# A change to a kernel

A Trainium2 kernel in raw Bass. Each change is traced through the code before it is run; then its result is given, and at the end why.

## The inputs

From the reference program:

~~~python
kernel_name = 'mk_flamingo_gated_d1_seqx_r4_e6f380'
~~~

The reference program's inputs, by name, type and shape:

~~~text
x: float32 [8, 512, 256]
ctx_1024: float32 [8, 512, 256]
g_xattn: float32 [1]
g_ffn: float32 [1]
L0_xattn_igate_w: float32 [8, 768]
L0_xattn_igate_b: float32 [8]
L0_xattn_fgate_w: float32 [8, 768]
L0_xattn_fgate_b: float32 [8]
L0_xattn_ln_scale: float32 [256]
L0_ffn_w1: float32 [8, 704, 256]
L0_ffn_w2: float32 [8, 256, 704]
L0_ffn_w3: float32 [8, 704, 256]
L0_ffn_new_w1: float32 [1, 704, 256]
L0_ffn_new_w2: float32 [1, 256, 704]
L0_ffn_new_w3: float32 [1, 704, 256]
L0_ffn_gate_weight: float32 [8, 256]
L0_ffn_new_gate_weight: float32 [1, 256]
L0_ffn_gate_bias: float32 [1]
~~~

## The kernel

This version passes the check below. Parts that the changes do not touch are left out, as marked.

~~~python
from collections import namedtuple
from contextlib import ExitStack
import concourse.bass as bass
from concourse import mybir
ALU = mybir.AluOpType
ACT = mybir.ActivationFunctionType
AX = mybir.AxisListType
F32 = mybir.dt.float32
BF16 = mybir.dt.bfloat16
I32 = mybir.dt.int32
U32 = mybir.dt.uint32
P = 128
NB, S, D, NH = 8, 512, 256, 8
DH = D // NH
DV = DH + 1
NC = S // P
NT = NB * NC
BH = NB * NH
TOK = NB * S
NE, HID, TOPK = 9, 704, 2
KD = D // P
HG = 4
NM = 6
HREM = HID - 5 * P
W13 = KD * 2 * HID
W2C = NM * D
WE = W13 + W2C
WALL = NE * WE
WCH = WALL // NT
SLOT = 256
SIZE = (512, 256, 128, 64)
CAP = (9, 9, 9, 10)
NL = len(SIZE)
BASE = tuple(sum(s * c for s, c in zip(SIZE[:l], CAP[:l])) for l in range(NL))
FIRST = tuple(sum(CAP[:l]) for l in range(NL))
CUTS = (-SIZE[0],) + SIZE[1:] + tuple(-s for s in SIZE[:-1])
NSET = sum(CAP)
# ... lines 38 to 44 stand in the diff
NEG = -1e30
def build(nc, x, kv, wgate, fib, lnrow, gsc, wroute, rbias, wts, out):
    with ExitStack() as ctx:
        def sb(name, shape, dt=F32):
            return ctx.enter_context(nc.sbuf_tensor(name, shape, dt))
        def sem(name):
            return ctx.enter_context(nc.semaphore(name))
# ... lines 52 to 56 left out
        y_d = dram("y_d", [TOK, YW], F32)
        bank = ctx.enter_context(nc.psum_tensor("bank", [P, 8, 512], F32))
# ... lines 59 to 62 left out
        identf = sb("identf", [P, P]); identb = sb("identb", [P, P], BF16)
# ... lines 64 to 70 left out
        wr = sb("wr", [P, KD, NE]); rb = sb("rb", [P, NE])
# ... lines 72 to 76 left out
        yT = [sb(f"yT{w}", [P, KD, P]) for w in range(2)]; lg = sb("lg", [P, NT, NE])
        attn_ctx = ExitStack()
        def attn(name, shape, dt=F32):
            return attn_ctx.enter_context(nc.sbuf_tensor(name, shape, dt))
# ... lines 81 to 89 left out
        def late(name, shape, dt=F32):
            return late_ctx.enter_context(nc.sbuf_tensor(name, shape, dt))
# ... lines 92 to 100 left out
        def early(name, shape, dt=F32):
            return early_ctx.enter_context(nc.sbuf_tensor(name, shape, dt))
# ... lines 103 to 112 left out
        s_iota = sem("s_iota"); s_const = sem("s_const"); s_small = sem("s_small"); s_tanh = sem("s_tanh")
        s_set = sem("s_set"); s_set1 = sem("s_set1"); s_wz = sem("s_wz"); s_mz = sem("s_mz"); s_sel = sem("s_sel"); s_wwin = sem("s_wwin"); s_lsg = sem("s_lsg")
        a_x = [sem(f"a_x{n}") for n in range(NB)]; a_k = [sem(f"a_k{n}") for n in range(NB)]
        a_st = sem("a_st"); a_mv = sem("a_mv"); a_lv = sem("a_lv"); a_rs = sem("a_rs"); a_q = sem("a_q")
        a_tr = sem("a_tr"); a_qt = sem("a_qt"); a_gp = sem("a_gp")
        g_act = sem("g_act"); g_pl = sem("g_pl"); g_dve = sem("g_dve"); g_am = sem("g_am"); g_col = sem("g_col")
        g_dec = sem("g_dec"); g_e = sem("g_e"); s_dec = sem("s_dec"); g_cols = sem("g_cols")
        b_kv = [sem(f"b_kv{w}") for w in range(2)]
        b_am = [sem(f"b_am{w}") for w in range(2)]; b_e = [sem(f"b_e{w}") for w in range(2)]; b_qe = sem("b_qe")
        b_dl = sem("b_dl"); b_s = sem("b_s"); b_D = sem("b_D"); b_C = sem("b_C")
        b_kw = sem("b_kw"); b_uz = sem("b_uz"); b_st = sem("b_st")
        b_h = sem("b_h"); b_n = sem("b_n"); b_ho = sem("b_ho")
        b_Ch = sem("b_Ch"); b_Cl = sem("b_Cl"); b_vh = sem("b_vh"); b_vl = sem("b_vl")
        w_in = [sem(f"w_in{w}") for w in range(2)]; w_hi = sem("w_hi"); w_lo = sem("w_lo")
        w_out = [sem(f"w_out{w}") for w in range(2)]
        c_x = [sem(f"c_x{w}") for w in range(2)]; c_st2 = sem("c_st2"); c_mv2 = sem("c_mv2"); c_st3 = sem("c_st3"); c_mv3 = sem("c_mv3")
        c_nb = sem("c_nb"); c_lv = sem("c_lv"); c_rs = sem("c_rs"); c_xa = sem("c_xa"); c_xn = sem("c_xn"); c_x2 = sem("c_x2"); c_y = sem("c_y"); c_yT = sem("c_yT"); c_yc = sem("c_yc")
        c_lp = sem("c_lp"); c_lg = sem("c_lg"); c_x2o = [sem(f"c_x2o{c}") for c in range(NC)]; c_yo = [sem(f"c_yo{c}") for c in range(NC)]
        s_pace = sem("s_pace")
        def fence(eng):
            eng.sem_inc(s_pace, 1)
        def ge(eng, sem, val):
            if isinstance(val, int):
                if val > 0:
                    eng.wait_ge(sem, val)
                return
            eng.wait_ge(sem, val)
            if eng.engine in (nc.sync.engine, nc.gpsimd.engine):
                fence(eng)
# ... lines 142 to 242 left out
        GATES = bank[:, 4, :]
# ... lines 244 to 246 left out
        def a_pe_gates(pe, p):
            pair = (ORDER[2 * p], ORDER[2 * p + 1])
            def tiles4(row, src, k, stop):
                for first, col0 in ((0, BH), (BH, 2 * BH)):
                    for n in pair:
                        o = col0 - n % 4 * NH
                        q = first + n // 4 * 32
                        mm = nc.tensor.matmul(GATES[q:q + 32, :], wwin[:, row, o:o + 32], src[:, n, :, k * P:(k + 1) * P],
# ... lines 255 to 261 left out
            for k in range(KD):
                mm = tiles4(k, qT, k, p == NB // 2 - 1 and k == KD - 1)
            mm.then_inc(a_gp, 1)
        def a_pe_turn(pe, i):
            for v in range(2):
                ge(pe, a_q, i * NC + (2 * v + 2))
                ge(pe, a_qt, i * 2 + (v - 3))
                for j in range(2):
                    for k in range(KD):
                        mm = nc.tensor.transpose(bank[:, 2 * (i % 2) + v, (2 * j + k) * P:(2 * j + k + 1) * P],
# ... lines 272 to 300 left out
        def g_pe_all(pe):
            pe.wait_ge(g_act, 7)
            for k, src in enumerate((gw, gn)):
                for c in range(NC):
                    mm = nc.tensor.transpose(bank[:, 2 + k, c * BH:(c + 1) * BH], src[:, c * P:(c + 1) * P],
# ... lines 306 to 368 left out
        UO = 2 * P
        LG0 = 2 * P
# ... lines 371 to 408 left out
        def w_pool(pool, n):
# ... lines 410 to 413 left out
            for i in range(3):
                cols = slice(i * third, (i + 1) * third)
                ins = nc.gpsimd.tensor_tensor(whl[w][:, 1, cols], wst[w][:, cols], whl[w][:, 0, cols], ALU.subtract)
            ins.then_inc(w_lo, 1)
        def b_s_pe(pe, t):
# ... lines 419 to 421 left out
            for g in range(2):
                for j in range(HG):
                    rows = slice(DH * j, DH * (j + 1))
                    mm = nc.tensor.matmul(bank[:, 4 + j, g * P:(g + 1) * P], kT[rows, b, c, g * P:(g + 1) * P],
                                          qT[rows, b, c, g * P:(g + 1) * P], start=True, stop=True)
            if t and c:
                u = t - 1
                ge(pe, b_kw, states(u) + 1)
                for g in range(2):
                    for j in range(HG):
                        hd = g * HG + j
                        mm = nc.tensor.matmul(bank[DH * j:DH * (j + 1), 4 + g, UO + DV * j:UO + DV * (j + 1)],
# ... lines 434 to 447 left out
        def b_pv_pe(pe, t):
# ... lines 449 to 458 left out
            for g in range(2):
# ... lines 460 to 467 left out
                for j in range(HG):
                    mm = nc.tensor.matmul(hp[:, g, j, :], Cl[k][:, j * P:(j + 1) * P], vp[t % 2][:, 0, g * HG + j, :],
# ... lines 470 to 490 left out
        def b_kw_pool(pool, t):
            b, c = t // NC, t % NC
            if c < NC - 1:
# ... lines 494 to 496 left out
                nc.gpsimd.tensor_tensor(kw[t % 2][:, :].rearrange("p (h e) -> p h e", e=DH), vk,
                                        col[:, t, 0:NH].unsqueeze(2).to_broadcast([P, NH, DH]), ALU.mult).then_inc(b_kw, 1)
        def b_qe_pool(pool, t):
            b, c = t // NC, t % NC
            if c:
                ge(pool, b_e[b % 2], 16 * HG * (b // 2 + 1))
                ge(pool, b_h, t - 1)
                nc.gpsimd.tensor_tensor(qE[t % 2][:, :].rearrange("p (g s) -> p g s", g=2),
                                        qT[:, b, c, :].rearrange("p (g s) -> p g s", g=2),
                                        EB[b % 2][:, :, c * P:(c + 1) * P], ALU.mult).then_inc(b_qe, 1)
        def b_c_dve(dve, t):
            for g in range(2):
# ... lines 509 to 513 left out
                nc.vector.scalar_tensor_tensor(by4(Cm[t % 2][g][:, :]), bank[:, 4:8, g * P:(g + 1) * P], SCALE,
                                               by4(Dm[t % 2][g][:, :]), ALU.mult, ALU.mult).then_inc(b_C, 1)
# ... lines 516 to 521 left out
        def b_st_dve(dve, t):
            V = nc.vector
            b, c = t // NC, t % NC
            if c < NC - 1:
# ... lines 526 to 528 left out
                if c == 0:
                    V.tensor_copy(St[0][:, :, :], ub).then_inc(b_st, 1)
                else:
                    if t == 1:
                        ge(dve, s_dec, 16 * HG)
                    for g in range(2):
                        ins = V.scalar_tensor_tensor(St[c % 2][:, g, :], St[1 - c % 2][:, g, :], dec[:, b, g, c:c + 1],
                                                     ub[:, g, :], ALU.mult, ALU.add)
                    ins.then_inc(b_st, 1)
        def b_h_dve(dve, t):
# ... lines 539 to 545 left out
            V.scalar_tensor_tensor(byg(n2[:, :]), x, N_EPS, byg(n1[:, :]), ALU.add, ALU.max).then_inc(b_n, 1)
            ge(dve, b_n, t * 3 + 2)
            V.reciprocal(n3[:, :], n2[:, :]).then_inc(b_n, 1)
            ge(dve, b_n, t * 3 + 3)
            ge(dve, c_xn, t - 3)
            V.tensor_tensor(h[:, c, :].rearrange("p (g h e) -> p g h e", g=2, e=DH), hp[:, :, :, 0:DH],
                            byg(n3[:, :]).unsqueeze(3).to_broadcast([P, 2, HG, DH]), ALU.mult).then_inc(b_ho, 1)
# ... lines 553 to 578 left out
        def c_nb_dve(dve, t):
# ... lines 580 to 586 left out
            nc.vector.scalar_tensor_tensor(nb[:, r, lo:hi], mv[:, r, lo:hi, 0], -1.0, rs[:, r, lo:hi], ALU.mult, ALU.mult).then_inc(c_nb, 1)
        def c_hn_act(act, t):
# ... lines 589 to 592 left out
            nc.scalar.activation(x2[:, c, :], h[:, c, :], ACT.Identity, bias=nb[:, c, 0:1], scale=rs[:, c, 0:1]).then_inc(c_xn, 1)
        def c_y_act(act, t):
# ... lines 595 to 599 left out
            nc.scalar.activation(y[:, c, :], x2[:, c, :], ACT.Identity, bias=nb[:, r, 1:2], scale=rs[:, r, 1:2]).then_inc(c_y, 1)
        def c_rs_act(act, t):
# ... lines 602 to 604 left out
            ge(act, c_mv3, t - 1)
            ge(act, c_xn, t - 3)
            ge(act, c_y, t - 5)
# ... lines 608 to 621 stand in the diff
            ge(pool, c_xn, t + 1)
            G.tensor_tensor(x2[:, c, :], x2[:, c, :], lsg[:, :], ALU.mult).then_inc(c_xa, 1)
            ge(pool, c_xa, t + 1)
            ge(pool, c_x[b % 2], 16 * (b // 2) + 16)
# ... lines 626 to 641 stand in the diff
            if 0 <= t < NT:
                b_pv_pe(pe, t)
            if 1 <= t + 2 < NT:
# ... lines 645 to 655 stand in the diff
                c_y_act(act, t - 3)
            if 1 <= t + 2 < NT:
# ... lines 658 to 664 stand in the diff
            if 0 <= t < NT + 2:
                c_rs_act(act, t)
            if t in PIECE:
# ... lines 668 to 674 left out
        def slot_dve(dve, t):
# ... lines 676 to 680 left out
                c_stx_dve(dve, t - 2)
            if 0 <= t + 1 < NT - 1:
# ... lines 683 to 688 stand in the diff
                b_cl_dve(dve, t + 2)
        def slot_pool(pool, t):
# ... lines 691 to 712 left out
            if 0 <= t - 4 < NT:
                c_y_store(sp, t - 4)
# ... lines 715 to 721 stand in the diff
        ends4 = sb("ends4", [P, NL, NE]); beg4 = sb("beg4", [P, NL, NE]); thr = sb("thr", [P, NL - 1, NE]); jmp = sb("jmp", [P, NL - 1, NE])
        off = sb("off", [P, NE]); setp = sb("setp", [P, 1]); held = sb("held", [P, NL, NE]); sid = sb("sid", [P, 1])
        sdg = sb("sdg", [P, NSET], BF16); past = sb("past", [P, NL - 1, NE, NT])
        pk = sb("pk", [P, 2, NE, NT]); pk1 = sb("pk1", [P, 2, NT]); pki = sb("pki", [P, 2, NT], I32)
        qki = sb("qki", [P, 2, NT], I32); qk = sb("qk", [P, 2, NT]); rk = sb("rk", [P, 2, NT])
        eoff = sb("eoff", [1, NSET], I32)
        rkb = sb("rkb", [P, 2, NT], BF16); qkb = sb("qkb", [P, 2, NT], BF16)
# ... lines 729 to 735 stand in the diff
        PARTS = ((0, NT - 8), (NT - 8, NT))
        NTOP = 13
        def r_score_dve(dve, i):
            V = nc.vector
            a, z = PARTS[i]
            dve.wait_ge(c_lg, z // NC)
            V.tensor_tensor(zr[:, a:z, :], lg[:, a:z, :], rb[:, :].unsqueeze(1).to_broadcast([P, z - a, NE]), ALU.add).then_inc(r_act, 1)
        def r_score_act(act, i):
# ... lines 744 to 773 stand in the diff
            def step(ins):
                n[0] += 1
# ... lines 776 to 793 stand in the diff
            step(V.tensor_tensor(Cx[:, :, :].rearrange("p e t -> p (e t)"), Ci[:, :, :].rearrange("p e t -> p (e t)"), totp,
                                 ALU.subtract))
            first = Cx[:, :, 0]
            V.scalar_tensor_tensor(nei[:, :], Ci[:, :, NT - 1], 63.0, first, ALU.add, ALU.subtract)
            step(V.tensor_tensor(pos[:, :, :].rearrange("p e t -> p (e t)"), bank[:, 0, 0:NE * NT],
                                 Cx[:, :, :].rearrange("p e t -> p (e t)"), ALU.add))
# ... lines 800 to 809 left out
            V.scalar_tensor_tensor(held[:, :, :], ends4[:, :, :], setp[:, 0:1], turn[:, :, :], ALU.is_le, ALU.mult)
            step(V.tensor_tensor(past[:, :, :, :], pos[:, :, :].unsqueeze(1).to_broadcast([P, NL - 1, NE, NT]),
                                 thr[:, :, :].unsqueeze(3).to_broadcast([P, NL - 1, NE, NT]), ALU.is_ge))
            V.tensor_tensor(jmp[:, :, :], beg4[:, 1:, :], ends4[:, 0:NL - 1, :], ALU.subtract)
            V.tensor_tensor(off[:, :], beg4[:, 0, :], first, ALU.subtract)
            step(V.tensor_reduce(sid[:, :], held[:, :, :].rearrange("p l e -> p (l e)"), AX.X, ALU.add))
# ... lines 816 to 826 stand in the diff
            step(V.tensor_copy(qkb[:, :, :], qki[:, :, :]))
            step(V.scalar_tensor_tensor(rkb[:, :, :], qk[:, :, :], -float(P), pk1[:, :, :], ALU.mult, ALU.add))
            for w in range(2):
# ... lines 830 to 838 stand in the diff
            V = nc.vector
            w, t0 = i % 2, i * NC
            ge(dve, r_qv, i - 1)
            V.tensor_tensor(Qe[w][:, :, :, :], rowjb[:, 0:NQ].unsqueeze(1).unsqueeze(1).to_broadcast([P, 2, NC, NQ]),
                            qkb[:, :, t0:t0 + NC].unsqueeze(3).to_broadcast([P, 2, NC, NQ]), ALU.is_equal).then_inc(r_Q, 1)
            ge(dve, r_mm, i - 1)
            V.tensor_tensor(R_[w][:, :, :, :], rowjb[:, :].unsqueeze(1).unsqueeze(1).to_broadcast([P, 2, NC, P]),
                            rkb[:, :, t0:t0 + NC].unsqueeze(3).to_broadcast([P, 2, NC, P]), ALU.is_equal).then_inc(r_R, 1)
        def r_onehot_act(act, i):
# ... lines 848 to 852 left out
            for t in range(NC):
                ins = nc.scalar.activation(Qv[w][:, :, t, 1, :], Qe[w][:, :, t, :], ACT.Copy, scale=float(t0 + t))
            ins.then_inc(r_qv, 1)
        def r_onehot_pe(pe, i):
# ... lines 857 to 859 left out
            for k in range(2):
                for t in range(NC):
                    mm = nc.tensor.matmul(bank[:, 2, 0:2 * NQ], R_[w][:, k, t, :], Qv[w][:, k, t, :, :].rearrange("p v q -> p (v q)"),
                                          start=(i == 0 and k == 0 and t == 0), stop=(i == NB - 1 and k == 1 and t == NC - 1))
            mm.then_inc(r_mm, 1)
        def r_tab_dve(dve):
            V = nc.vector
            dve.wait_ge(r_mm, NB)
            V.tensor_copy(tB[:, :], bank[:, 2, 0:NQ]).then_inc(r_tab, 1)
# ... lines 869 to 883 stand in the diff
                col = (BASE[l] + SIZE[l] * i) // P
                least = l == NL - 1
                for half in range(max(SIZE[l] // SLOT, 1)):
                    pn = min(SIZE[l], P)
                    tiles = [(NQ + i // 2 if least and i % 2 else col + 2 * half + j, 0, pn) for j in range(max(min(SIZE[l], SLOT) // P, 1))]
# ... lines 889 to 892 left out
        SL = slots()
        NS, LAG = len(SL), 6
        last = {sl.set: s for s, sl in enumerate(SL)}
        small = lambda s: SL[s].n < P
        done = lambda s: SL[s].n0 + len(SL[s].groups)
        landed = lambda s, w=None: sum(16 * len(SL[u].tiles) for u in range(s + 1) if w in (None, u % 3))
        turned = lambda s: [u for u in ([], [2, 3])[s] if u < NS] if s < 2 else [u for u in (s + 2,) if u < NS]
        SM = P // 2
        w13 = [sb(f"w13_{w}", [P, 2, W13], BF16) for w in range(W3)]
        w2_ = [sb(f"w2_{w}", [P, 2, W2C], BF16) for w in range(W3)]
        xg = [sb(f"xg{w}", [P, 2, YW]) for w in range(3)]
        xh = [sb(f"xh{w}", [P, KD, SLOT], BF16) for w in range(2)]
        xl = [sb(f"xl{w}", [P, KD, SLOT], BF16) for w in range(2)]
        hh = [sb(f"hh{w}", [P, NM, SLOT], BF16) for w in range(2)]
# ... lines 907 to 919 stand in the diff
            if n >= W3:
                ge(sp, f_l1, done(last[n - W3]))
            sp.dma_start(w13[n % W3][:, :, :], w_d[:, :, bass.ds(e, W13)]).then_inc(f_w1[n % W3], 16)
        def f_w2_sync(sp, n):
            e = sp.value_load(eoff[0:1, KIND[n]:KIND[n] + 1], min_val=0, max_val=(NE - 1) * WE)
            if n >= W3:
                ge(sp, f_y, last[n - W3] + 1)
            sp.dma_start(w2_[n % W3][:, :, :], w_d[:, :, bass.ds(e + W13, W2C)]).then_inc(f_w2[n % W3], 16)
        def f_gather(pool, s):
            ge(pool, f_T, s - 2)
            ge(pool, f_cwt, s - 2)
            for j, (c, a, z) in enumerate(SL[s].tiles):
                nc.gpsimd.indirect_dma_start(xg[s % 3][a:z, j, :], None, y_d,
# ... lines 933 to 940 stand in the diff
        XT = lambda w: bank[:, w, :].rearrange("p (k t) -> p k t", k=KD)
        def f_T_pe(pe, s):
# ... lines 943 to 945 left out
            for j, (c, a, z) in enumerate(SL[s].tiles):
                for k in range(KD):
                    mm = nc.tensor.transpose(XT(w)[:, k, j * P:j * P + z - a], xg[s % 3][a:z, j, k * P:(k + 1) * P], identf[a:z, a:z])
            mm.then_inc(f_T, 1)
        def products(dst, pairs):
            for n, (l, r) in enumerate(pairs):
                mm = nc.tensor.matmul(dst, l, r, start=(n == 0), stop=(n == len(pairs) - 1))
            return mm
        def f_l1_pe(pe, s):
            sl, w = SL[s], s % 2
            N = sl.n
            wt = w13[sl.set % W3]
# ... lines 958 to 960 left out
            for g, group in enumerate(sl.groups):
                n = sl.n0 + g
                ge(pe, f_hf, n - 3)
                for i, m in enumerate(group):
                    for q in range(2 if m < NM - 1 else 1):
                        pairs = []
                        for k in range(KD):
                            c0 = k * 2 * HID + (2 * m + q) * P
                            H_, L_ = wt[:, 0, c0:c0 + P], wt[:, 1, c0:c0 + P]
                            pairs += [(H_, xh[w][:, k, 0:N]), (H_, xl[w][:, k, 0:N]), (L_, xh[w][:, k, 0:N])]
                        o = (3 * q + i) * SM if small(s) else q * SLOT
                        mm = products(bank[:, 2 + n % 4, o:o + N], pairs)
                mm.then_inc(f_l1, 1)
        def f_l2_pe(pe, s):
            sl, w = SL[s], s % 2
            wt = w2_[sl.set % W3]
            ge(pe, f_w2[sl.set % W3], (sl.set // W3) * 16 + 16)
            ge(pe, f_hh, done(s))
            ge(pe, f_hl, done(s))
            ge(pe, f_res, s - 1)
            for j in range(len(sl.tiles)):
                pairs = []
                toks = slice(j * P, j * P + min(P, sl.n))
                for m in range(NM):
                    c0 = m * D
                    hi = hh[w][:, m, toks]
                    pairs += [(hi, 0, c0), (hi, 1, c0)]
                    if m < NM - 1:
                        pairs.append((hl_[w][:, m, toks], 0, c0))
                if small(s):
                    for n, (l, v, c0) in enumerate(pairs):
                        for u in range(2):
                            mm = nc.tensor.matmul(bank[u * SM:(u + 1) * SM, 6 + w, 0:P], l, wt[:, v, c0 + u * P:c0 + (u + 1) * P],
# ... lines 994 to 1000 stand in the diff
            if s:
                ge(act, f_l1, done(s - 2) if s > 1 else 0)
            nc.scalar.copy(xh[w][:, :, 0:N], XT(w)[:, :, 0:N]).then_inc(f_xh, 1)
        def f_x_dve(dve, s):
            V = nc.vector
            w, N, nj = s % 2, SL[s].n, len(SL[s].tiles)
            a, z = SL[s].tiles[0][1:]
# ... lines 1008 to 1014 stand in the diff
                ge(dve, f_l1, done(s - 2))
            V.tensor_tensor(xl[w][:, :, 0:N], XT(w)[:, :, 0:N], xh[w][:, :, 0:N], ALU.subtract).then_inc(f_xl, 1)
        by3 = lambda t: t.rearrange("p (m t) -> p m t", t=SM)
        def f_h_act(act, s):
            sl, w = SL[s], s % 2
            N = sl.n
            def hi(g):
# ... lines 1022 to 1026 left out
                if not small(s):
                    K, m = (P if group[0] < NM - 1 else HREM), group[0]
                    ins = nc.scalar.copy(hh[w][0:K, m, 0:N], t[0:K, 0:N])
                elif g == 0:
                    ins = nc.scalar.copy(hh[w][:, 0:3, 0:N], by3(t[:, 0:3 * SM]))
                else:
                    nc.scalar.copy(hh[w][:, 3:5, 0:N], by3(t[:, 0:2 * SM]))
                    ins = nc.scalar.copy(hh[w][0:HREM, 5, 0:N], t[0:HREM, 2 * SM:3 * SM])
                ins.then_inc(f_hh, 1)
            for g, group in enumerate(sl.groups):
                n = sl.n0 + g
                K, W = (P, 3 * SM) if small(s) else ((P if group[0] < NM - 1 else HREM), N)
                ge(act, f_l1, n + 1)
                ge(act, f_hf, n - 1)
                nc.scalar.activation(sg[n % 2][0:K, 0:W], bank[0:K, 2 + n % 4, 0:W], ACT.Silu).then_inc(f_sg, 1)
# ... lines 1042 to 1044 left out
        def f_h_dve(dve, s):
            V = nc.vector
            sl, w = SL[s], s % 2
            N, nj = sl.n, len(sl.tiles)
            a, z = sl.tiles[0][1:]
            def lo(g):
# ... lines 1051 to 1055 left out
                last5 = lambda c: V.tensor_tensor(hh[w][HREM:P, 5, 0:N], t[0:HREM, c:c + N], hh[w][0:HREM, 5, 0:N], ALU.subtract)
                if small(s):
                    if g == 0:
                        ins = V.tensor_tensor(hl_[w][:, 0:3, 0:N], by3(t[:, 0:3 * SM]), hh[w][:, 0:3, 0:N], ALU.subtract)
                    else:
                        V.tensor_tensor(hl_[w][:, 3:5, 0:N], by3(t[:, 0:2 * SM]), hh[w][:, 3:5, 0:N], ALU.subtract)
                        ins = last5(2 * SM)
                elif group[0] < NM - 1:
                    m = group[0]
                    ins = V.tensor_tensor(hl_[w][:, m, 0:N], t[:, 0:N], hh[w][:, m, 0:N], ALU.subtract)
                else:
                    ins = last5(0)
                ins.then_inc(f_hl, 1)
            ge(dve, f_cwt, s + 1)
# ... lines 1070 to 1078 stand in the diff
                b, t, u = bank[:, 2 + n % 4, :], hf[n % 3], sg[n % 2]
                ge(dve, f_sg, n + 1)
                ge(dve, f_hl, n - 2)
                ge(dve, f_hh, n - 2)
                if small(s):
                    W = (3 if g == 0 else 2) * SM
                    ins = V.tensor_tensor(t[:, 0:W], u[:, 0:W], b[:, 3 * SM:3 * SM + W], ALU.mult)
                    if g:
                        ins = V.tensor_tensor(t[0:HREM, W:W + SM], u[0:HREM, W:W + SM], b[HREM:P, W:W + SM], ALU.mult)
                elif group[0] < NM - 1:
                    ins = V.tensor_tensor(t[:, 0:N], u[:, 0:N], b[:, SLOT:SLOT + N], ALU.mult)
                else:
                    ins = V.tensor_tensor(t[0:HREM, 0:N], u[0:HREM, 0:N], b[HREM:P, 0:N], ALU.mult)
                ins.then_inc(f_hf, 1)
                if g:
                    lo(g - 1)
            lo(len(sl.groups) - 1)
# ... lines 1096 to 1102 stand in the diff
                for u in range(2):
                    half = slice(u * SM, (u + 1) * SM)
                    ins = nc.vector.tensor_scalar(res[s % 3][a:z, 0, u * P:(u + 1) * P], bank[half, 6 + w, 0:P], cws[w][half, 0:1], None,
# ... lines 1106 to 1114 stand in the diff
            a_x_sync(sp, ORDER[0])
            a_x_sync(sp, ORDER[1])
            sp.dma_start(wg[:, :, :], wgate).then_inc(s_small, 16)
# ... lines 1118 to 1120 left out
            sp.dma_start(wr[:, :, :], wroute).then_inc(s_small, 16)
# ... lines 1122 to 1130 left out
            sp.dma_start(vb[0][:, :, :], v_v[:, 0:NC, D:D + NH * DV]).then_inc(b_kv[0], 16)
# ... lines 1132 to 1137 left out
            g_e_sync(sp)
            b_e_sync(sp, 0)
            for t in range(NT + 4):
# ... lines 1141 to 1150 stand in the diff
                f_w2_sync(sp, n)
            for n in range(W3, NSET + 1):
                if n < NSET:
# ... lines 1154 to 1157 left out
        def _(act):
# ... lines 1159 to 1169 left out
            b_vh_act(act, 0)
            w_hi_act(act, 2)
            w_store(act, 1)
# ... lines 1173 to 1182 stand in the diff
            f_x_act(act, 1)
            for s in range(NS):
                f_h_act(act, s)
# ... lines 1186 to 1188 left out
        def _(dve):
# ... lines 1190 to 1193 left out
            for n in range(NB):
                a_qn_dve(dve, n)
                if n < NB - 2:
                    a_stats_dve(dve, n + 2)
            lsg_dve(dve)
# ... lines 1199 to 1207 stand in the diff
            f_x_dve(dve, 1)
            for s in range(NS):
# ... lines 1210 to 1217 stand in the diff
            consts_pool(pool)
            sets_pool(pool)
# ... lines 1220 to 1225 left out
            b_kw_pool(pool, 0)
            for n in range(2, NAHEAD):
# ... lines 1228 to 1240 stand in the diff
        @block.tensor
        def _(pe):
            pe.wait_ge(s_const, NCONST)
            a_pe_bias(pe)
            for p in range(NB // 2):
# ... lines 1246 to 1253 left out
            pe.wait_ge(r_mb, 1)
            mb = Mb[:, :, :].rearrange("p e t -> p (e t)")
            nc.tensor.matmul(bank[:, 0, 0:NE * NT], upperb[:, :], mb, start=True, stop=True).then_inc(r_rk, 1)
            nc.tensor.matmul(bank[:, 1, 0:NE * NT], onesb[:, :], mb, start=True, stop=True).then_inc(r_rk, 1)
            pe.wait_ge(r_dg, 1)
            nc.tensor.matmul(bank[:, 4, 0:NSET], onesb[:, :], sdg[:, :], start=True, stop=True).then_inc(r_id, 1)
            for i in range(NB):
                r_onehot_pe(pe, i)
            for i in range(14):
                nc.tensor.matmul(bank[:, 5, :], identb[:, :], maskb[:, :].unsqueeze(1).to_broadcast([P, HG, P]),
                                 start=True, stop=True)
            f_T_pe(pe, 0)
            f_T_pe(pe, 1)
            for s in range(NS):
# ... lines 1268 to 1275 stand in the diff
    import numpy as np
    a = {k: np.asarray(v) for k, v in i.items()}
    x = a['x'].reshape(TOK, D)
    ctx = a['ctx_1024'].reshape(NT, P, D)
    kT = ctx.transpose(0, 2, 1).reshape(NT, KD, P, P).transpose(0, 2, 1, 3).reshape(NT, P, D)
# ... lines 1281 to 1317 left out
~~~

## The check

Each version is built for the chip and then run in the instruction-level simulator with its race detector on. The run must end, and the outputs must be finite and agree with the reference within bounds. A version can fail by a data race, a semaphore race, a deadlock, NaN or inf, wrong values, a read of memory that it has not written, or a refusal by the build. The simulator fills memory that was never written with NaN and refuses most reads of bytes that still belong to an earlier tile.

## Change 1, to the kernel above

~~~diff
--- before.py
+++ after.py
@@ -38,7 +38,7 @@
 NQ = sum(s * c for s, c in zip(SIZE, CAP)) // P
 W3 = 3
 NAHEAD = 3
-YW = D + 16
+YW = D + 2 * NE
 SKIP = 8192.0
 LN_EPS, N_EPS, TOP_EPS = 1e-5, 1e-6, 1e-20
 SCALE = float(1.0 / DH ** 0.5)
@@ -608,14 +608,18 @@
             nc.scalar.activation(lv[:, r, lo:hi], mv[:, r, lo:hi, 1], ACT.Ln, bias=eps_c[:, 0:1]).then_inc(c_lv, 1)
             ge(act, c_lv, t + 1)
             nc.scalar.activation(rs[:, r, lo:hi], lv[:, r, lo:hi], ACT.Exp, scale=-0.5).then_inc(c_rs, 1)
+        def turned_y(t):
+            return bank[:, 3 if t < NT - NC else 4 + t % NC, 0:KD * P]
+        def logits(b, c=0, n=NC):
+            first = (LG0 if b < NB - 1 else 0) + c * NE
+            return bank[:, 3 if b < NB - 1 else 0, first:first + n * NE]
         def c_yc_act(act, t):
             ge(act, c_yT, t + 1)
             ge(act, c_lp, t - 1)
-            nc.scalar.copy(yT[t % 2][:, :, :].rearrange("p k t -> p (k t)"), bank[:, 3, 0:KD * P]).then_inc(c_yc, 1)
+            nc.scalar.copy(yT[t % 2][:, :, :].rearrange("p k t -> p (k t)"), turned_y(t)).then_inc(c_yc, 1)
         def c_lg_act(act, b):
             ge(act, c_lp, NC * (b + 1))
-            nc.scalar.copy(lg[:, b * NC:(b + 1) * NC, :].rearrange("p c e -> p (c e)"),
-                           bank[:, 3, LG0:LG0 + NC * NE]).then_inc(c_lg, 1)
+            nc.scalar.copy(lg[:, b * NC:(b + 1) * NC, :].rearrange("p c e -> p (c e)"), logits(b)).then_inc(c_lg, 1)
         def c_pool(pool, t):
             G = nc.gpsimd
             b, c = t // NC, t % NC
@@ -626,16 +630,23 @@
             G.tensor_tensor(x2[:, c, :], x2[:, c, :], xc[b % 2][:, c, :], ALU.add).then_inc(c_x2, 1)
         def c_T_pe(pe, t):
             ge(pe, c_y, t + 1)
-            ge(pe, c_yc, t)
+            if t < NT - NC:
+                ge(pe, c_yc, t)
+            else:
+                ge(pe, b_C, 2 * NT)
+                ge(pe, b_st, 3 * NB)
             for k in range(KD):
-                mm = nc.tensor.transpose(bank[:, 3, k * P:(k + 1) * P], y[:, t % NC, k * P:(k + 1) * P], identf[:, :])
+                mm = nc.tensor.transpose(turned_y(t)[:, k * P:(k + 1) * P], y[:, t % NC, k * P:(k + 1) * P], identf[:, :])
             mm.then_inc(c_yT, 1)
         def c_lg_pe(pe, t):
             b, c = t // NC, t % NC
             ge(pe, c_yc, t + 1)
-            ge(pe, c_lg, b)
+            if b < NB - 1:
+                ge(pe, c_lg, b)
+            else:
+                ge(pe, b_D, 2 * NT)
             for k in range(KD):
-                mm = nc.tensor.matmul(bank[:, 3, LG0 + c * NE:LG0 + (c + 1) * NE], yT[t % 2][:, k, :], wr[:, k, :],
+                mm = nc.tensor.matmul(logits(b, c, 1), yT[t % 2][:, k, :], wr[:, k, :],
                                       start=(k == 0), stop=(k == KD - 1))
             mm.then_inc(c_lp, 1)
         def slot_pe(pe, t):
@@ -645,11 +656,15 @@
                 b_s_pe(pe, t + 2)
             if 1 <= t + 3 < NT:
                 b_dl_pe(pe, t + 3)
+            if t >= NT and t - 4 < NT:
+                c_T_pe(pe, t - 4)
             if 0 <= t - 5 < NT:
                 c_lg_pe(pe, t - 5)
-            if 0 <= t - 4 < NT:
+            if 0 <= t - 4 < NT and t < NT:
                 c_T_pe(pe, t - 4)
         def slot_act(act, t):
+            if t >= NT and t - 5 < NT:
+                c_yc_act(act, t - 5)
             if 0 <= t - 1 < NT:
                 c_hn_act(act, t - 1)
             if 0 <= t - 3 < NT:
@@ -658,7 +673,7 @@
                 b_exp_act(act, t + 2)
             if 1 <= t + 1 < NT:
                 b_vh_act(act, t + 1)
-            if 0 <= t - 5 < NT:
+            if 0 <= t - 5 < NT and t < NT:
                 c_yc_act(act, t - 5)
             if t >= 9 and (t - 9) % NC == 0:
                 c_lg_act(act, (t - 9) // NC)
@@ -683,6 +698,10 @@
                 b_st_dve(dve, t + 1)
             if 0 <= t + 2 < NT:
                 b_c_dve(dve, t + 2)
+            if t == NT:
+                r_max_dve(dve, 0, 0)
+            if t == NT + 1:
+                r_mark_dve(dve, 0, 0)
             if 0 <= t < NT + 2:
                 c_nb_dve(dve, t)
             if 0 <= t + 2 < NT:
@@ -715,7 +734,7 @@
         zr = sb("zr", [P, NT, NE]); s2 = sb("s2", [P, NT, NE]); V1 = sb("V1", [P, 2, NT]); W1 = sb("W1", [P, 2, NT]); er = sb("er", [P, NT, NE]); sc = sb("sc", [P, NT, NE]); sr = sb("sr", [P, NT, NE])
         den = sb("den", [P, NT]); rd = sb("rd", [P, NT]); ck = sb("ck", [P, 2, NT]);
         Mk = sb("Mk", [P, 2, NE, NT]); Mb = sb("Mb", [P, NE, NT], BF16)
-        cwm = sb("cwm", [P, 2, NT, NE]); cw16 = sb("cw16", [P, NT, 16])
+        cwk = sb("cwk", [P, NT, 2, NE])
         Ci = sb("Ci", [P, NE, NT]); Cx = sb("Cx", [P, NE, NT]); pos = sb("pos", [P, NE, NT])
         pos2 = sb("pos2", [P, NE, NT])
         nei = sb("nei", [P, NE], I32); li = sb("li", [P, 2 * NL - 1, NE], I32); lf7 = sb("lf7", [P, 2 * NL - 1, NE])
@@ -729,7 +748,7 @@
         R_ = [sb(f"R{w}", [P, 2, NC, P], BF16) for w in range(2)]; Qe = [sb(f"Qe{w}", [P, 2, NC, NQ], BF16) for w in range(2)]
         Qv = [sb(f"Qv{w}", [P, 2, NC, 2, NQ], BF16) for w in range(2)]; T1 = sb("T1", [P, NQ])
         TG = sb("TG", [P, NQ + CAP[-1] // 2], I32); TS = sb("TS", [P, NQ + CAP[-1] // 2], I32); TE = sb("TE", [P, NSET, NE]); tA = sb("tA", [P, NQ]); tB = sb("tB", [P, NQ])
-        r_ch = sem("r_ch"); r_top = sem("r_top"); r_act = sem("r_act"); r_mb = sem("r_mb"); r_rk = sem("r_rk"); r_cw = sem("r_cw")
+        r_ch = sem("r_ch"); r_top = sem("r_top"); r_act = sem("r_act"); r_mb = sem("r_mb"); r_rk = sem("r_rk"); r_cw = sem("r_cw"); r_ck = sem("r_ck")
         r_cwo = sem("r_cwo"); r_eoff = sem("r_eoff"); r_R = sem("r_R"); r_Q = sem("r_Q"); r_mm = sem("r_mm")
         r_qv = sem("r_qv"); r_dg = sem("r_dg"); r_id = sem("r_id")
         r_tab = sem("r_tab")
@@ -744,30 +763,43 @@
             a, z = PARTS[i]
             act.wait_ge(r_act, 2 * i + 1)
             nc.scalar.activation(er[:, a:z, :], zr[:, a:z, :], ACT.Exp, scale=-1.0).then_inc(r_act, 1)
-        def r_choose_dve(dve, i):
+        def r_top_step(dve, ins, i, n):
+            ins.then_inc(r_top, 1)
+            dve.wait_ge(r_top, i * NTOP + n)
+        def r_wide(i, v):
+            return v.unsqueeze(2).to_broadcast([P, PARTS[i][1] - PARTS[i][0], NE])
+        def r_rev(i):
+            return revj[:, :].unsqueeze(1).to_broadcast([P, PARTS[i][1] - PARTS[i][0], NE])
+        def r_sigmoid_dve(dve, i):
             V = nc.vector
             a, z = PARTS[i]
-            n = z - a
-            done = [i * NTOP]
-            def step(ins):
-                done[0] += 1
-                ins.then_inc(r_top, 1)
-                dve.wait_ge(r_top, done[0])
-            rev = revj[:, :].unsqueeze(1).to_broadcast([P, n, NE])
-            per = lambda v: v.unsqueeze(2).to_broadcast([P, n, NE])
             dve.wait_ge(r_act, 2 * i + 2)
-            step(V.tensor_scalar(sr[:, a:z, :], er[:, a:z, :], 1.0, None, ALU.add))
-            step(V.reciprocal(sc[:, a:z, :], sr[:, a:z, :]))
-            for k in range(2):
-                s = (sc, s2)[k][:, a:z, :]
-                step(V.tensor_reduce(V1[:, k, a:z], s, AX.X, ALU.max))
-                step(V.tensor_tensor(sr[:, a:z, :], s, per(V1[:, k, a:z]), ALU.is_equal))
-                step(V.tensor_tensor(er[:, a:z, :], sr[:, a:z, :], rev, ALU.mult))
-                step(V.tensor_reduce(W1[:, k, a:z], er[:, a:z, :], AX.X, ALU.max))
-                mk = Mk[:, k, :, a:z].rearrange("p e t -> p t e")
-                step(V.tensor_tensor(mk, per(W1[:, k, a:z]), rev, ALU.is_equal))
-                if k == 0:
-                    step(V.scalar_tensor_tensor(s2[:, a:z, :], mk, -4.0, s, ALU.mult, ALU.add))
+            r_top_step(dve, V.tensor_scalar(sr[:, a:z, :], er[:, a:z, :], 1.0, None, ALU.add), i, 1)
+            r_top_step(dve, V.reciprocal(sc[:, a:z, :], sr[:, a:z, :]), i, 2)
+        def r_max_dve(dve, i, k):
+            V = nc.vector
+            a, z = PARTS[i]
+            s = (sc, s2)[k][:, a:z, :]
+            r_top_step(dve, V.tensor_reduce(V1[:, k, a:z], s, AX.X, ALU.max), i, 6 * k + 3)
+            r_top_step(dve, V.tensor_tensor(sr[:, a:z, :], s, r_wide(i, V1[:, k, a:z]), ALU.is_equal), i, 6 * k + 4)
+        def r_first_dve(dve, i, k):
+            V = nc.vector
+            a, z = PARTS[i]
+            r_top_step(dve, V.tensor_tensor(er[:, a:z, :], sr[:, a:z, :], r_rev(i), ALU.mult), i, 6 * k + 5)
+            r_top_step(dve, V.tensor_reduce(W1[:, k, a:z], er[:, a:z, :], AX.X, ALU.max), i, 6 * k + 6)
+        def r_mark_dve(dve, i, k):
+            V = nc.vector
+            a, z = PARTS[i]
+            mk = Mk[:, k, :, a:z].rearrange("p e t -> p t e")
+            r_top_step(dve, V.tensor_tensor(mk, r_wide(i, W1[:, k, a:z]), r_rev(i), ALU.is_equal), i, 6 * k + 7)
+            if k == 0:
+                r_top_step(dve, V.scalar_tensor_tensor(s2[:, a:z, :], mk, -4.0, sc[:, a:z, :], ALU.mult, ALU.add), i, 8)
+        def r_cw_act(act):
+            act.wait_ge(r_ck, 1)
+            for t in range(NT):
+                for k in range(2):
+                    ins = nc.scalar.activation(cwk[:, t, k, :], Mk[:, k, :, t], ACT.Identity, scale=ck[:, k, t:t + 1])
+            ins.then_inc(r_cw, 1)
         def r_dve(dve):
             V = nc.vector
             n = [0]
@@ -776,18 +808,17 @@
                 ins.then_inc(r_ch, 1)
                 dve.wait_ge(r_ch, n[0])
             r_score_dve(dve, 1)
-            r_choose_dve(dve, 1)
+            r_sigmoid_dve(dve, 1)
+            for k in range(2):
+                r_max_dve(dve, 1, k)
+                r_first_dve(dve, 1, k)
+                r_mark_dve(dve, 1, k)
             dve.wait_ge(r_top, 2 * NTOP)
+            V.tensor_tensor(Mb[:, :, :], Mk[:, 0, :, :], Mk[:, 1, :, :], ALU.add).then_inc(r_mb, 1)
             step(V.scalar_tensor_tensor(den[:, :], V1[:, 0, :], TOP_EPS, V1[:, 1, :], ALU.add, ALU.add))
             step(V.reciprocal(rd[:, :], den[:, :]))
-            step(V.scalar_tensor_tensor(ck[:, :, :], V1[:, :, :], tg[:, 1:2], rd[:, :].unsqueeze(1).to_broadcast([P, 2, NT]),
-                                        ALU.mult, ALU.mult))
-            V.tensor_tensor(Mb[:, :, :], Mk[:, 0, :, :], Mk[:, 1, :, :], ALU.add).then_inc(r_mb, 1)
-            for k in range(2):
-                step(V.tensor_tensor(cwm[:, k, :, :], Mk[:, k, :, :].rearrange("p e t -> p t e"),
-                                     ck[:, k, :].unsqueeze(2).to_broadcast([P, NT, NE]), ALU.mult))
-            V.memset(cw16[:, :, NE:16], 0.0).then_inc(r_cw, 1)
-            V.tensor_tensor(cw16[:, :, 0:NE], cwm[:, 0, :, :], cwm[:, 1, :, :], ALU.add).then_inc(r_cw, 1)
+            V.scalar_tensor_tensor(ck[:, :, :], V1[:, :, :], tg[:, 1:2], rd[:, :].unsqueeze(1).to_broadcast([P, 2, NT]),
+                                   ALU.mult, ALU.mult).then_inc(r_ck, 1)
             dve.wait_ge(r_rk, 2)
             totp = bank[:, 1, 0:NE * NT]
             step(V.tensor_tensor_scan(Ci[:, :, :].rearrange("p e t -> p (e t)"), ones_row[:, 0:NE * NT], totp, 0.0, ALU.mult, ALU.add))
@@ -816,11 +847,12 @@
             V.tensor_scalar(sdg[:, :], identb[:, 0:NSET], sid[:, 0:1], None, ALU.mult).then_inc(r_dg, 1)
             V.tensor_tensor(pos2[:, :, :], pos[:, :, :], off[:, :].unsqueeze(2).to_broadcast([P, NE, NT]), ALU.add)
             step(V.tensor_tensor(past[:, :, :, :], past[:, :, :, :], jmp[:, :, :].unsqueeze(3).to_broadcast([P, NL - 1, NE, NT]), ALU.mult))
+            dve.wait_ge(r_id, 1)
+            V.tensor_scalar(eoff[:, :], bank[0:1, 4, 0:NSET], float(WE), None, ALU.mult).then_inc(r_eoff, 1)
             for l in range(NL - 1):
                 step(V.tensor_tensor(pos2[:, :, :], pos2[:, :, :], past[:, l, :, :], ALU.add))
-            for k in range(2):
-                step(V.tensor_tensor(pk[:, k, :, :], Mk[:, k, :, :], pos2[:, :, :], ALU.mult))
-                step(V.tensor_reduce(pk1[:, k, :], pk[:, k, :, :].rearrange("p e t -> p t e"), AX.X, ALU.add))
+            step(V.tensor_tensor(pk[:, :, :, :], Mk[:, :, :, :], pos2[:, :, :].unsqueeze(1).to_broadcast([P, 2, NE, NT]), ALU.mult))
+            step(V.tensor_reduce(pk1[:, :, :], pk[:, :, :, :].rearrange("p k e t -> p k t e"), AX.X, ALU.add))
             step(V.tensor_copy(pki[:, :, :], pk1[:, :, :]))
             step(V.tensor_scalar(qki[:, :, :], pki[:, :, :], 7, None, ALU.arith_shift_right))
             step(V.tensor_copy(qk[:, :, :], qki[:, :, :]))
@@ -830,9 +862,6 @@
                 dve.wait_ge(w_out[w], 16 * NT // 2)
             for i in range(NB):
                 r_onehot_dve(dve, i)
-                if i == 0:
-                    dve.wait_ge(r_id, 1)
-                    V.tensor_scalar(eoff[:, :], bank[0:1, 4, 0:NSET], float(WE), None, ALU.mult).then_inc(r_eoff, 1)
             V.tensor_tensor(TE[:, :, :], bank[:, 4, 0:NSET].unsqueeze(2).to_broadcast([P, NSET, NE]),
                             rowj[:, 0:NE].unsqueeze(1).to_broadcast([P, NSET, NE]), ALU.is_equal).then_inc(r_tab, 1)
         def r_onehot_dve(dve, i):
@@ -869,15 +898,15 @@
             dve.wait_ge(r_tab, 2)
             V.scalar_tensor_tensor(T1[:, :], bank[:, 2, NQ:2 * NQ], float(P), tB[:, :], ALU.mult, ALU.add).then_inc(r_tab, 1)
             dve.wait_ge(r_tab, 3)
+            odd = slice(NQ - CAP[-1] // 2, NQ)
+            V.tensor_scalar(TG[:, 0:NQ], T1[:, :], -1.0, 0.0, ALU.add, ALU.max).then_inc(r_tab, 1)
+            V.tensor_scalar(TG[0:SIZE[-1], NQ:], T1[SIZE[-1]:P, odd], -1.0, 0.0, ALU.add, ALU.max).then_inc(r_tab, 1)
             V.tensor_scalar(tA[:, :], T1[:, :], 0.0, SKIP, ALU.is_equal, ALU.mult).then_inc(r_tab, 1)
-            V.tensor_scalar(TG[:, 0:NQ], T1[:, :], -1.0, 0.0, ALU.add, ALU.max).then_inc(r_tab, 1)
-            odd = slice(NQ - CAP[-1] // 2, NQ)
-            V.tensor_scalar(TG[0:SIZE[-1], NQ:], T1[SIZE[-1]:P, odd], -1.0, 0.0, ALU.add, ALU.max).then_inc(r_tab, 1)
             dve.wait_ge(r_tab, 6)
             V.scalar_tensor_tensor(TS[:, 0:NQ], T1[:, :], -1.0, tA[:, :], ALU.add, ALU.add).then_inc(r_tab, 1)
             V.scalar_tensor_tensor(TS[0:SIZE[-1], NQ:], T1[SIZE[-1]:P, odd], -1.0, tA[SIZE[-1]:P, odd], ALU.add, ALU.add).then_inc(r_tab, 1)
         Slot = namedtuple("Slot", "set kind n tiles groups n0")
-        SEQ = [(3, 0)] + [(l, i + (l == 3)) for i in range(CAP[0]) for l in range(4)]
+        SEQ = [(3, 0)] + [(l, i + (l == 3)) for i in range(CAP[0]) for l in ((0, 1, 2, 3) if i < CAP[0] - 1 else (0, 2, 3, 1))]
         def slots():
             made, n0 = [], 0
             for n, (l, i) in enumerate(SEQ):
@@ -907,13 +936,13 @@
         hl_ = [sb(f"hlo{w}", [P, NM, SLOT], BF16) for w in range(2)]
         sg = [sb(f"sg{w}", [P, SLOT]) for w in range(2)]
         hf = [sb(f"hf{w}", [P, SLOT]) for w in range(3)]
-        cwt = [sb(f"cwt{w}", [P, 2, NE]) for w in range(2)]
+        cwt = [sb(f"cwt{w}", [P, 2, 2, NE]) for w in range(2)]
         cws = [sb(f"cws{w}", [P, 2]) for w in range(2)]
         res = [sb(f"res{w}", [P, 2, D]) for w in range(3)]
         f_w1 = [sem(f"f_w1{w}") for w in range(W3)]; f_w2 = [sem(f"f_w2{w}") for w in range(W3)]; f_xg = [sem(f"f_xg{w}") for w in range(3)]
         f_T = sem("f_T"); f_xh = sem("f_xh"); f_xl = sem("f_xl"); f_l1 = sem("f_l1"); f_sg = sem("f_sg")
         f_hf = sem("f_hf"); f_hh = sem("f_hh"); f_hl = sem("f_hl"); f_y = sem("f_y"); f_cwt = sem("f_cwt")
-        f_cws = sem("f_cws"); f_res = sem("f_res"); f_out = sem("f_out")
+        f_cws = sem("f_cws"); f_yl = sem("f_yl"); f_rl = sem("f_rl"); f_res = sem("f_res"); f_out = sem("f_out")
         KIND = {sl.set: sl.kind for sl in SL}
         def f_w1_sync(sp, n):
             e = sp.value_load(eoff[0:1, KIND[n]:KIND[n] + 1], min_val=0, max_val=(NE - 1) * WE)
@@ -933,8 +962,11 @@
                                              bass.IndirectOffsetOnAxis(ap=TG[a:z, c:c + 1], axis=0)).then_inc(f_xg[s % 3], 16)
         def f_scatter(pool, s):
             ge(pool, f_out, landed(s - 1))
-            ge(pool, f_res, s + 1)
+            if s < NS - 1:
+                ge(pool, f_res, s + 1)
             for j, (c, a, z) in enumerate(SL[s].tiles):
+                if s == NS - 1:
+                    ge(pool, f_rl, j + 1)
                 nc.gpsimd.indirect_dma_start(out, bass.IndirectOffsetOnAxis(ap=TS[a:z, c:c + 1], axis=0),
                                              res[s % 3][a:z, j, :], None, bounds_check=TOK - 1, oob_is_err=False,
                                              compute_op=ALU.add).then_inc(f_out, 16)
@@ -971,6 +1003,8 @@
                         o = (3 * q + i) * SM if small(s) else q * SLOT
                         mm = products(bank[:, 2 + n % 4, o:o + N], pairs)
                 mm.then_inc(f_l1, 1)
+        def summed(s, j):
+            return bank[:, 0 if s == NS - 1 and j == 0 else 6 + s % 2, j * D:(j + 1) * D]
         def f_l2_pe(pe, s):
             sl, w = SL[s], s % 2
             wt = w2_[sl.set % W3]
@@ -993,8 +1027,11 @@
                             mm = nc.tensor.matmul(bank[u * SM:(u + 1) * SM, 6 + w, 0:P], l, wt[:, v, c0 + u * P:c0 + (u + 1) * P],
                                                   start=(n == 0), stop=(n == len(pairs) - 1))
                 else:
-                    mm = products(bank[:, 6 + w, j * D:(j + 1) * D], [(l, wt[:, v, c0:c0 + D]) for l, v, c0 in pairs])
-            mm.then_inc(f_y, 1)
+                    mm = products(summed(s, j), [(l, wt[:, v, c0:c0 + D]) for l, v, c0 in pairs])
+                if s == NS - 1:
+                    mm.then_inc(f_yl, 1)
+            if s < NS - 1:
+                mm.then_inc(f_y, 1)
         def f_x_act(act, s):
             w, N = s % 2, SL[s].n
             ge(act, f_T, s + 1)
@@ -1008,7 +1045,8 @@
             k = SL[s].kind
             ge(dve, f_xg[s % 3], landed(s, s % 3))
             ge(dve, f_cws, s - 1)
-            V.tensor_tensor(cwt[w][a:z, 0:nj, :], xg[s % 3][a:z, 0:nj, D:D + NE], TE[a:z, k:k + 1, :].to_broadcast([z - a, nj, NE]),
+            V.tensor_tensor(cwt[w][a:z, 0:nj, :, :], xg[s % 3][a:z, 0:nj, D:YW].rearrange("p j (k e) -> p j k e", k=2),
+                            TE[a:z, k:k + 1, :].unsqueeze(1).to_broadcast([z - a, nj, 2, NE]),
                             ALU.mult).then_inc(f_cwt, 1)
             ge(dve, f_xh, s + 1)
             if s > 1:
@@ -1070,9 +1108,9 @@
             ge(dve, f_res, s - 1)
             if small(s):
                 for u in range(2):
-                    ins = V.tensor_reduce(cws[w][u * SM:(u + 1) * SM, 0:1], cwt[w][a:z, 0:1, :], AX.X, ALU.add)
+                    ins = V.tensor_reduce(cws[w][u * SM:(u + 1) * SM, 0:1], cwt[w][a:z, 0:1, :, :].rearrange("p j k e -> p j (k e)"), AX.X, ALU.add)
             else:
-                ins = V.tensor_reduce(cws[w][:, 0:nj], cwt[w][:, 0:nj, :], AX.X, ALU.add)
+                ins = V.tensor_reduce(cws[w][:, 0:nj], cwt[w][:, 0:nj, :, :].rearrange("p j k e -> p j (k e)"), AX.X, ALU.add)
             ins.then_inc(f_cws, 1)
             for g, group in enumerate(sl.groups):
                 n = sl.n0 + g
@@ -1096,7 +1134,8 @@
         def f_e_dve(dve, s):
             sl, w = SL[s], s % 2
             a, z = sl.tiles[0][1:]
-            ge(dve, f_y, s + 1)
+            if s < NS - 1:
+                ge(dve, f_y, s + 1)
             ge(dve, f_cws, s + 1)
             ge(dve, f_out, landed(s - 3))
             if small(s):
@@ -1106,9 +1145,14 @@
                                                   ALU.mult)
             else:
                 for j in range(len(sl.tiles)):
-                    ins = nc.vector.tensor_scalar(res[s % 3][:, j, :], bank[:, 6 + w, j * D:(j + 1) * D], cws[w][:, j:j + 1], None,
+                    if s == NS - 1:
+                        ge(dve, f_yl, j + 1)
+                    ins = nc.vector.tensor_scalar(res[s % 3][:, j, :], summed(s, j), cws[w][:, j:j + 1], None,
                                                   ALU.mult)
-            ins.then_inc(f_res, 1)
+                    if s == NS - 1:
+                        ins.then_inc(f_rl, 1)
+            if s < NS - 1:
+                ins.then_inc(f_res, 1)
         block = ctx.enter_context(nc.Block())
         @block.sync
         def _(sp):
@@ -1141,10 +1185,10 @@
                 slot_sync(sp, t)
             for w in range(2):
                 sp.wait_ge(w_out[w], 16 * NT // 2)
-            sp.wait_ge(r_cw, 2)
+            sp.wait_ge(r_cw, 1)
             for c in range(NC):
                 sp.wait_ge(c_yo[c], 16 * NB)
-            sp.dma_start(y_d[:, D:YW].rearrange("(t p) e -> p t e", p=P), cw16[:, :, :]).then_inc(r_cwo, 16)
+            sp.dma_start(y_d[:, D:YW].rearrange("(t p) e -> p t e", p=P), cwk[:, :, :, :].rearrange("p t k e -> p t (k e)")).then_inc(r_cwo, 16)
             sp.wait_ge(r_eoff, 1)
             for n in range(W3):
                 f_w1_sync(sp, n)
@@ -1173,10 +1217,11 @@
             b_exp_act(act, 0)
             b_ch_act(act, 0)
             for t in range(-1, NT + 6):
+                if t == NT - 2:
+                    r_score_act(act, 0)
                 slot_act(act, t)
-                if t == NT:
-                    r_score_act(act, 0)
             r_score_act(act, 1)
+            r_cw_act(act)
             for i in range(NB):
                 r_onehot_act(act, i)
             f_x_act(act, 0)
@@ -1199,9 +1244,14 @@
             g_dvef(dve)
             for t in range(-2, NT + 3):
                 slot_dve(dve, t)
+                if t == NT - 3:
+                    r_score_dve(dve, 0)
+                if t == NT - 2:
+                    r_sigmoid_dve(dve, 0)
                 if t == NT:
-                    r_score_dve(dve, 0)
-            r_choose_dve(dve, 0)
+                    r_first_dve(dve, 0, 0)
+            for part in (r_max_dve, r_first_dve, r_mark_dve):
+                part(dve, 0, 1)
             r_dve(dve)
             r_tab_dve(dve)
             f_x_dve(dve, 0)
@@ -1210,8 +1260,10 @@
                 f_h_dve(dve, s)
                 for u in turned(s):
                     f_x_dve(dve, u)
-                if s:
+                if 0 < s < NS - 1:
                     f_e_dve(dve, s - 1)
+                if s == NS - 2:
+                    f_e_dve(dve, s)
             f_e_dve(dve, NS - 1)
         @block.gpsimd
         def _(pool):
@@ -1228,13 +1280,15 @@
                 w_pool(pool, n)
             for t in range(-1, NT + 1):
                 slot_pool(pool, t)
-            pool.wait_ge(r_tab, 8)
+            pool.wait_ge(r_tab, 5)
             pool.wait_ge(r_cwo, 16)
             for c in range(NC):
                 pool.wait_ge(c_x2o[c], 16 * NB)
             for s in range(NS + LAG):
                 if s < NS:
                     f_gather(pool, s)
+                if s == LAG:
+                    pool.wait_ge(r_tab, 8)
                 if s >= LAG:
                     f_scatter(pool, s - LAG)
             pool.wait_ge(f_out, landed(NS - 1))
@@ -1268,8 +1322,10 @@
                 f_l1_pe(pe, s)
                 for u in turned(s):
                     f_T_pe(pe, u)
-                if s:
+                if 0 < s < NS - 1:
                     f_l2_pe(pe, s - 1)
+                if s == NS - 2:
+                    f_l2_pe(pe, s)
             f_l2_pe(pe, NS - 1)
 _IN = ['x', 'kv', 'wgate', 'fib', 'lnrow', 'gsc', 'wroute', 'rbias', 'wts']
 def layout(i):
~~~

### Trace

1. Hunks in order.
- YW becomes 256+18=274.
- `turned_y`/`logits`: tokens 28..31 turn in banks 4..7, batch 7 logits go to bank 0.
- `c_T_pe` and `c_lg_pe` get new waits; slot order changes on PE and ACT for t>=32.
- The `slot_dve` tail calls `r_max_dve` and `r_mark_dve`.
- `cwk` replaces `cwm`/`cw16`; semaphore `r_ck`.
- `r_choose_dve` is split into parts; `r_cw_act` is new; `ck` loses its step.
- `eoff` moves earlier; `pk` becomes one operation.
- TG is written before tA; SEQ's last round is reordered.
- `cwt` is [P,2,2,NE]; new `f_yl`, `f_rl`; last scatter per tile.
- `summed` puts (last slot, j=0) in bank 0.
- `f_x_dve`/`f_h_dve` take wider shapes; `r_cw` wait is 1; `r_score` moves to slots 29/30; pool waits `r_tab` 5, then 8; the last loops are reordered.

2. YW. The DMA pairs `y_d[:, D:YW]` as [128,32,18] with `cwk` as [P,32,(2*9)]: equal. `xg` is [P,2,YW] and the gather takes whole rows. `xg[...][D:YW]` splits into k=2, e=9. TE slice [n,1,9] unsqueezed is [n,1,1,9], broadcast to [n,nj,2,9]. The operand has three free dims, like `past`. The reduce runs over 18 contiguous values. Old coefficients summed k before the multiply; now after, and a token has one nonzero per expert at most, so the sum is equal.

3. Banks 4..7 for t=28..31. Could `c_T_pe` write where S or the state update is unread? `b_c_dve` increments `b_C` twice per t: 64 = 2*NT. `b_st` increments for c<3: 3*8=24 = 3*NB. Both waits are full totals, so the last DVE reads of columns 0:256 and of UO.. are done. Each bank is used once, so dropping `c_yc` is sound. ACT copying bank 4 for t=28 meets PE writing bank 5: distinct banks.

4. Bank 0 for batch 7. `c_lg_pe` waits `b_D` 2*NT. The lines that increment `b_D` are left out; with D computed per group as `b_C` is, 64 is the total. Readers: `c_lg_act(7)` at t=37 waits `c_lp` 32. The later `r_rk` matmul into bank 0 waits `r_mb`, behind `r_score_dve(1)`, which waits `c_lg` 8. Closed. For t=27, b=6 still uses bank 3 and `c_lg` 6; `c_lg_act(6)` at t=33 reads bank 3 after all transposes there: the last is c_T(27), before `c_lp` 28.

5. Can the swapped order hang? PE slot 32: c_T(28) needs `c_y` 29, ACT slot 31. Then c_lg(27) needs `c_yc` 28, ACT slot 32 head, needing `c_yT` 28 from PE slot 31. ACT slot 33: yc(28) needs PE slot 32. ACT slot 36: yc(31) needs PE slot 35, which needs `c_y` 32 from ACT slot 34. No cycle. `yT` reuse keeps `c_lp` t-1.

6. Moved routing. DVE after slot 29 waits `c_lg` 24//4=6; ACT issues c_lg(5) at slot 29, needing c_lp 24 from PE slot 28. ACT then waits `r_act` 1 before slot 30. DVE slot 30 comes after, and sigmoid waits `r_act` 2. No printed wait in DVE slot 29 asks for ACT slot 30. `r_act` values 1,2,3,4 stay ordered because sigmoid(0) precedes score(1) on DVE.

7. `r_top` counts, i=0: sigmoid 1,2; max 3,4 (t=32); first 5,6 (after 32); mark 7,8 (t=33); then 9,10,11,12,13. i=1 starts at 13 and reaches 26=2*NTOP. Each reader follows a wait on its writer, as the Trainium skill's VectorE page requires for a same-engine read-after-write.

8. Do `zr`, `er`, `sc`, `sr` share bytes with attention buffers still live in slot 29? The close of `attn_ctx` stands in lines left out. The listing shows only that they are allocated by `sb` after the attention pools. Undecided by printed lines; it stays the main doubt.

9. `r_cw_act`. `ck` increments `r_ck`; DVE had waited `r_top` 26 before it, so Mk is complete too. ACT reads SBUF Mk [P,9] and a [P,1] scale, legal. All 64 writes cover cwk; the last increments `r_cw`, and ACT is strict FIFO. The store waits 1. No DVE step reads `ck`, so the missing `r_ch` increment unbalances nothing: `n[0]` counts steps only.

10. `eoff`. `r_dg` is incremented just above; PE then writes bank 4 and `r_id`, with no need of later DVE work. SP's `w13` loads may start earlier, but SP first waits `w_out`, `r_cw`, `c_yo`, and `r_eoff` comes after `c_lg` 8, so attention is over. `pk` [P,2,9,32] with pos2 broadcast is three free dims; the reduce to [P,2,32] runs over e. Values match.

11. TG. `r_tab`: TE 1, tB 2, T1 3, TG 4 and 5, tA 6, TS 7 and 8. Pool's gathers need TG: wait 5. Scatter(0) runs at s=6 after wait 8. DVE still waits 6 for tA. DVE does not depend on gathers for TS, so no loop.

12. SEQ. Ends (0,8),(2,8),(3,9),(1,8); 37 entries. Slots: 18+9+9+10=46. Slot 45 has size 256, two tiles, not small, so `summed` and the per-tile branch fit. Slot 44 is small, tile column 68+4=72 of 73.

13. Last slots. PE s=43: l1(43), T(45), l2(42). s=44: l1(44), l2(43), l2(44). s=45: l1(45), then l2(45). DVE: f_e(43), f_e(44) in s=44, none in s=45, f_e(45) last. `f_y` and `f_res` total 45. f_h_dve(45) needs `f_res` 44, met. l2(44) needs `done(44)`, produced by s=44 work that needs no l1(45). No cycle.

14. Bank 0 for slot 45, j=0. XT(0) was last written by T(44) and read by `xh`/`xl`(44). The waits of `f_l1_pe` are left out, but its matmuls use those results before l2(45). T(45) uses bank 1. Bank 7 for j=1 follows `f_res` 44. DVE reads bank 0 while PE writes bank 7, so the PSUM page's bank collision does not arise. `f_yl` and `f_rl` each go 1, 2, and scatter j waits j+1. `res[0]` reuse waits `landed(42)`.

15. Space. `cwk` is 2304 B against 4352 B; growth in `xg` (48 B) and `cwt` (144 B) is smaller. Three semaphores are added: `r_ck`, `f_yl`, `f_rl`.

16. Weighing. Every printed count and bank resolves. The riskiest new access is the PE transpose into banks 4..7, closed by `ge(pe, b_C, 2 * NT)` and `ge(pe, b_st, 3 * NB)`. The remaining doubt is the earlier write of `zr` in memory whose history is not printed, which would show as a race. The forecast is a pass.

Verdict before the run: it passes the check (chance of passing: 75 in 100).

### Result

The version passed the check. It also gave the right result on a Trainium2 chip.

## Why change 1 passed

A near version failed with a data race:

~~~text
PsumBankConflict: PSUM bank conflict (core 0): DVE READ(bank) and the earlier PE WRITE(bank) both use PSUM bank 7, partitions 0-31, and nothing orders them: the earlier instruction is PE instruction #6331 and engine DVE is only synchronized with PE instructions through #6314.
Prior Instruction I-16898 :  PE Matmult out=[dt.float32@bank_set+3840:[[4096, 128], [1, 256]]] in=[dt.bfloat16@w2_0_set+2816:[[3072, 128], [1, 256]], dt.bfloat16@hh1_set+1408:[[1536, 128], [1, 128]]] start_tensor_calc=False stop_tensor_calc=True tile_size=(128, 128) tile_position=(0, 0)  update:S[f_yl]++1
[cut]
~~~

From that version to this one:

~~~diff
--- before.py
+++ after.py
@@ -1004,4 +1004,6 @@
                         mm = products(bank[:, 2 + n % 4, o:o + N], pairs)
                 mm.then_inc(f_l1, 1)
+        def summed(s, j):
+            return bank[:, 0 if s == NS - 1 and j == 0 else 6 + s % 2, j * D:(j + 1) * D]
         def f_l2_pe(pe, s):
             sl, w = SL[s], s % 2
@@ -1026,5 +1028,5 @@
                                                   start=(n == 0), stop=(n == len(pairs) - 1))
                 else:
-                    mm = products(bank[:, 6 + w, j * D:(j + 1) * D], [(l, wt[:, v, c0:c0 + D]) for l, v, c0 in pairs])
+                    mm = products(summed(s, j), [(l, wt[:, v, c0:c0 + D]) for l, v, c0 in pairs])
                 if s == NS - 1:
                     mm.then_inc(f_yl, 1)
@@ -1146,5 +1148,5 @@
                     if s == NS - 1:
                         ge(dve, f_yl, j + 1)
-                    ins = nc.vector.tensor_scalar(res[s % 3][:, j, :], bank[:, 6 + w, j * D:(j + 1) * D], cws[w][:, j:j + 1], None,
+                    ins = nc.vector.tensor_scalar(res[s % 3][:, j, :], summed(s, j), cws[w][:, j:j + 1], None,
                                                   ALU.mult)
                     if s == NS - 1:
~~~

The easiest place to break is the last slot, where DVE may start on tile 0 while PE still sums tile 1. There `ge(dve, f_yl, j + 1)` orders DVE only behind tile j. In the near version both tiles of slot 45 sat in `bank[:, 6 + w, j * D:(j + 1) * D]`, bank 7 for both.

The message shows it. The PE write at `bank_set+3840` is 7*512+256, tile 1 in bank 7. DVE was synchronized through #6314, and the write is #6331. The 17 instructions between match one tile's chain, 5*3+2 matmuls, so #6314 is likely tile 0's last matmul and the DVE read likely tile 0's scaling.

The columns are disjoint, yet the checker's message applies a rule by bank and partitions. The Trainium skill's PSUM page agrees: two engines in one bank and quadrant at once collide, even at disjoint columns.

`return bank[:, 0 if s == NS - 1 and j == 0 else 6 + s % 2, j * D:(j + 1) * D]` puts tile 0 in bank 0, so DVE reads bank 0 while PE writes bank 7. Bank 0 is free: `f_l2_pe` waits `f_res` 44, from `f_e_dve(43)`, which DVE issues after `f_x_dve(44)`, the last DVE reader of XT(0), itself behind `f_xh` 45.

The trace in hindsight. The forecast was right. Step 14 decided it: bank 0 for tile 0, bank 7 for tile 1, with `f_yl` counting 1 and 2. Step 16 ranked the transposes into banks 4..7 as riskiest; the near run failed in the last slot instead.

Step 4 guessed the `b_D` total from left-out lines, and step 14 leaned on the left-out waits of `f_l1_pe`, though the printed `f_res` 44 wait closes that reuse. Step 3's claim that no other reader is left in banks 4..7 also rests partly on left-out lines, as does step 6 on the rest of the DVE slot. Step 8 left open whether `zr` shares bytes with live attention buffers; the checker's pass reports no such race.

To carry over. When a single completion signal over several PSUM tiles is split into one per tile, check that the tile being read and the tile still being written lie in different banks, or at least in different quadrants; disjoint columns of one bank and quadrant are not enough. Then check that the new bank's last reader is ordered before the new write.
